# Tap-grouped hat chunks that load only the source columns within reach, with the hat buffers cleared beforehand

A Trainium2 kernel in raw Bass, reviewed for correctness before it was run.

## The reference

~~~python
import numpy as np
import jax
import jax.numpy as jnp
def _softmax(x, axis=-1):
    return jax.nn.softmax(x, axis=axis)
def _gelu(x):
    return jax.nn.gelu(x, approximate=True)
def _silu(x):
    return jax.nn.silu(x)
def _sigmoid(x):
    return jax.nn.sigmoid(x)
def _layernorm(x, axis=-1, eps=1e-05):
    m = jnp.mean(x, axis=axis, keepdims=True)
    v = jnp.var(x, axis=axis, keepdims=True)
    return (x - m) / jnp.sqrt(v + eps)
def _scatter_add(tgt, idx, src, axis=0):
    return tgt.at[idx].add(src)
def _segment_sum(src, seg, n):
    return jax.ops.segment_sum(src, seg, n)
kernel_name = 'mk_conv_preact_d2_conv_nchw256_r2_dc9fe8'
def setup_inputs(seed: int=0):
    np.random.seed(seed)
    _w = jnp.asarray
    def _rec_inputs():
        import jax
        import jax.numpy as jnp
        _gk = jax.random.key(seed)
        x = -0.000125 + 0.9999 * jax.random.normal(jax.random.fold_in(_gk, 1), (2, 128, 128, 128), jnp.float32)
        return x
    x = _rec_inputs()
    def _L0_conv_setup():
        import jax, jax.numpy as jnp
        import numpy as np
        B, N, D = (2, 128, 128)
        key = jax.random.key(seed)
        ks = jax.random.split(key, 9)
        s = 1.0 / np.sqrt(D)
        return {'pair_repr': jax.random.normal(ks[0], (B, N, N, D), dtype=jnp.float32), 'Wa': jax.random.uniform(ks[1], (D, D), jnp.float32, -s, s), 'ba': jax.random.uniform(ks[2], (D,), jnp.float32, -s, s), 'Wb': jax.random.uniform(ks[3], (D, D), jnp.float32, -s, s), 'bb': jax.random.uniform(ks[4], (D,), jnp.float32, -s, s), 'Wg': jax.random.uniform(ks[5], (D, D), jnp.float32, -s, s), 'bg': jax.random.uniform(ks[6], (D,), jnp.float32, -s, s), 'Wo': jax.random.uniform(ks[7], (D, D), jnp.float32, -s, s), 'bo': jax.random.uniform(ks[8], (D,), jnp.float32, -s, s)}
    _L0_conv_all = _L0_conv_setup()
    _L0_conv_in = {k: v for k, v in _L0_conv_all.items() if k in ('Wa', 'ba', 'Wb', 'bb', 'Wg', 'bg', 'Wo', 'bo')}
    del _L0_conv_all
    def _L1_conv_setup():
        import jax, jax.numpy as jnp
        import numpy as np
        B, C, O, H, W = (8, 128, 128, 32, 32)
        K = 3
        def _bilinear_gather(x, py, px):
            Bb, Cc, Hh, Ww = x.shape
            y0f = jnp.floor(py)
            x0f = jnp.floor(px)
            wy = (py - y0f).reshape(Bb, 1, -1)
            wx = (px - x0f).reshape(Bb, 1, -1)
            y0 = y0f.astype(jnp.int32)
            x0 = x0f.astype(jnp.int32)
            flat = x.reshape(Bb, Cc, Hh * Ww)
            def gather(yi, xi):
                valid = (yi >= 0) & (yi < Hh) & (xi >= 0) & (xi < Ww)
                yc = jnp.clip(yi, 0, Hh - 1)
                xc = jnp.clip(xi, 0, Ww - 1)
                idx = (yc * Ww + xc).reshape(Bb, 1, -1)
                g = jnp.take_along_axis(flat, jnp.broadcast_to(idx, (Bb, Cc, idx.shape[-1])), axis=2)
                return g * valid.reshape(Bb, 1, -1).astype(x.dtype)
            v00 = gather(y0, x0)
            v01 = gather(y0, x0 + 1)
            v10 = gather(y0 + 1, x0)
            v11 = gather(y0 + 1, x0 + 1)
            return v00 * (1 - wy) * (1 - wx) + v01 * (1 - wy) * wx + v10 * wy * (1 - wx) + v11 * wy * wx
        key = jax.random.key(seed)
        k1, k2, k3 = jax.random.split(key, 3)
        x = jax.random.normal(k1, (B, C, H, W), dtype=jnp.float32)
        w_off = jax.random.normal(k2, (2 * K * K, C, K, K), dtype=jnp.float32) * 0.01
        b_off = jnp.zeros((2 * K * K,), dtype=jnp.float32)
        bound = float(np.sqrt(6.0 / (C * K * K + O * K * K)))
        w_def = jax.random.uniform(k3, (O, C, K, K), dtype=jnp.float32, minval=-bound, maxval=bound)
        return {'x': x, 'w_off': w_off, 'b_off': b_off, 'w_def': w_def}
    _L1_conv_all = _L1_conv_setup()
    _L1_conv_in = {k: v for k, v in _L1_conv_all.items() if k in ('w_off', 'b_off', 'w_def')}
    del _L1_conv_all
    return {'x': x, 'L0_conv_Wa': _L0_conv_in['Wa'], 'L0_conv_ba': _L0_conv_in['ba'], 'L0_conv_Wb': _L0_conv_in['Wb'], 'L0_conv_bb': _L0_conv_in['bb'], 'L0_conv_Wg': _L0_conv_in['Wg'], 'L0_conv_bg': _L0_conv_in['bg'], 'L0_conv_Wo': _L0_conv_in['Wo'], 'L0_conv_bo': _L0_conv_in['bo'], 'L1_conv_w_off': _L1_conv_in['w_off'], 'L1_conv_b_off': _L1_conv_in['b_off'], 'L1_conv_w_def': _L1_conv_in['w_def']}
def reference(x, L0_conv_Wa, L0_conv_ba, L0_conv_Wb, L0_conv_bb, L0_conv_Wg, L0_conv_bg, L0_conv_Wo, L0_conv_bo, L1_conv_w_off, L1_conv_b_off, L1_conv_w_def):
    import jax
    import jax.numpy as jnp
    def _L0_conv_ref(pair_repr, Wa, ba, Wb, bb, Wg, bg, Wo, bo):
        import jax, jax.numpy as jnp
        import numpy as np
        B, N, D = (2, 128, 128)
        a = pair_repr @ Wa + ba
        b = pair_repr @ Wb + bb
        g = jax.nn.sigmoid(pair_repr @ Wg + bg)
        ab = jnp.einsum('bijk,bikl->bijl', a, b)
        return g * ab @ Wo + bo
    def _L1_conv_ref(x, w_off, b_off, w_def):
        import jax, jax.numpy as jnp
        import numpy as np
        B, C, O, H, W = (8, 128, 128, 32, 32)
        K = 3
        def _bilinear_gather(x, py, px):
            Bb, Cc, Hh, Ww = x.shape
            y0f = jnp.floor(py)
            x0f = jnp.floor(px)
            wy = (py - y0f).reshape(Bb, 1, -1)
            wx = (px - x0f).reshape(Bb, 1, -1)
            y0 = y0f.astype(jnp.int32)
            x0 = x0f.astype(jnp.int32)
            flat = x.reshape(Bb, Cc, Hh * Ww)
            def gather(yi, xi):
                valid = (yi >= 0) & (yi < Hh) & (xi >= 0) & (xi < Ww)
                yc = jnp.clip(yi, 0, Hh - 1)
                xc = jnp.clip(xi, 0, Ww - 1)
                idx = (yc * Ww + xc).reshape(Bb, 1, -1)
                g = jnp.take_along_axis(flat, jnp.broadcast_to(idx, (Bb, Cc, idx.shape[-1])), axis=2)
                return g * valid.reshape(Bb, 1, -1).astype(x.dtype)
            v00 = gather(y0, x0)
            v01 = gather(y0, x0 + 1)
            v10 = gather(y0 + 1, x0)
            v11 = gather(y0 + 1, x0 + 1)
            return v00 * (1 - wy) * (1 - wx) + v01 * (1 - wy) * wx + v10 * wy * (1 - wx) + v11 * wy * wx
        x = jax.nn.relu(x)
        offset = jax.lax.conv_general_dilated(x, w_off, (1, 1), ((1, 1), (1, 1)), dimension_numbers=('NCHW', 'OIHW', 'NCHW')) + b_off[None, :, None, None]
        Bb, Cc, Hh, Ww = x.shape
        Ho, Wo = (offset.shape[2], offset.shape[3])
        K2 = K * K
        off = offset.reshape(Bb, K2, 2, Ho, Wo)
        ky, kx = jnp.meshgrid(jnp.arange(K), jnp.arange(K), indexing='ij')
        ky = ky.reshape(-1).astype(x.dtype)
        kx = kx.reshape(-1).astype(x.dtype)
        base_y = jnp.arange(Ho, dtype=x.dtype)[None, :, None] - 1.0 + ky[:, None, None]
        base_x = jnp.arange(Wo, dtype=x.dtype)[None, None, :] - 1.0 + kx[:, None, None]
        py = base_y + off[:, :, 0]
        px = base_x + off[:, :, 1]
        samp = _bilinear_gather(x, py, px).reshape(Bb, Cc, K2, Ho, Wo)
        out = jnp.einsum('bckhw,ock->bohw', samp, w_def.reshape(w_def.shape[0], Cc, K2))
        return out
    def _gn(v, G=32, eps=1e-05):
        B_, C_, H_, W_ = v.shape
        g = v.reshape(B_, G, C_ // G, H_, W_)
        m = jnp.mean(g, axis=(2, 3, 4), keepdims=True)
        s = jnp.var(g, axis=(2, 3, 4), keepdims=True)
        return ((g - m) / jnp.sqrt(s + eps)).reshape(v.shape)
    def _ln_c(v, eps=1e-06):
        m = jnp.mean(v, axis=1, keepdims=True)
        s = jnp.var(v, axis=1, keepdims=True)
        return (v - m) / jnp.sqrt(s + eps)
    def _ln_t(v, eps=1e-05):
        m = jnp.mean(v, axis=-1, keepdims=True)
        s = jnp.var(v, axis=-1, keepdims=True)
        return (v - m) / jnp.sqrt(s + eps)
    def _to_tokens(v):
        B_, C_, H_, W_ = v.shape
        return v.reshape(B_, C_, H_ * W_).transpose(0, 2, 1)
    def _from_tokens(t, like):
        B_, C_, H_, W_ = like.shape
        return t.transpose(0, 2, 1).reshape(B_, C_, H_, W_)
    x = x + _L0_conv_ref(_gn(x), L0_conv_Wa, L0_conv_ba, L0_conv_Wb, L0_conv_bb, L0_conv_Wg, L0_conv_bg, L0_conv_Wo, L0_conv_bo)
    x = x + _L1_conv_ref(_gn(x), L1_conv_w_off, L1_conv_b_off, L1_conv_w_def)
    return x
_drawn_inputs = setup_inputs
def setup_inputs(seed=0):
    import zlib
    import numpy as np
    out = dict(_drawn_inputs(seed))
    spreads = {'L1_conv_b_off': (0.0, 0.1)}
    factors = {'L0_conv_bg': 3.142}
    for name, (base, spread) in spreads.items():
        noise = np.random.default_rng([zlib.crc32(name.encode()), seed]).standard_normal(out[name].shape)
        drawn = base * np.exp(spread * noise) if base else spread * noise
        out[name] = jnp.asarray(drawn.astype(out[name].dtype))
    for name, factor in factors.items():
        out[name] = (out[name] * factor).astype(out[name].dtype)
    return out
~~~

## The kernel before

This version passed the check below.

Parts that the change does not touch are left out, as marked.

~~~python
from contextlib import ExitStack
import concourse.bass as bass
from concourse import mybir
IMGS, CH, HH, WW = 2, 128, 128, 128
P = 128
GC = 4
GROUPS = IMGS * CH // GC
GPI = CH // GC
FG = GC * WW
TAPS, NOFF = 9, 18
REACH = 2
MARGIN = REACH + 1
BR, WC = 4, 6
BPI = HH // BR
BANDS = IMGS * BPI
WINDOWS = -(-WW // WC)
LASTC = WW - (WINDOWS - 1) * WC
SRC_R, SRC_C = BR + 2 * MARGIN, WC + 2 * MARGIN
WPIX = SRC_R * SRC_C
PADR = HH + 2 * MARGIN
PADC = (WINDOWS - 1) * WC + SRC_C
BW = BR * WW
PAIRS = WINDOWS // 2
TGROUPS = -(-WINDOWS // 4)
BELOW_ALL = -1e30
EPS = 1e-5
TINY = 1e-30
ALU = mybir.AluOpType
ACT = mybir.ActivationFunctionType
AX = mybir.AxisListType
F32 = mybir.dt.float32
BF16 = mybir.dt.bfloat16
F16 = mybir.dt.float16
I32 = mybir.dt.int32
PART0, PART1, PART2, CONE = 0, 32, 64, 96
CROWS = 4
Y_ROWS, X_ROWS = SRC_R * TAPS, SRC_C * TAPS
RAW_AT = 96
CONST_AT = RAW_AT + NOFF
SUM_ROWS = CONST_AT + 3
TROWS = 3
CHUNK = TROWS * BW
IN_OFF = 16 * 3
IN_SELECT, SELECT_STEPS = 16 * 9, 8
BAND_STEPS, ROW_STEPS = 12, 2 + 4 * TAPS
ABG_STEPS = 11
W_STEPS = 16
FINAL_STEPS = 14
KROWS = CONE + CROWS
AXIS_ROWS = 32
OWN = 3 * TAPS
PIXEL_SCALE, WEIGHT_TOP = 128.0, 8192.0
DEF, OFF = 0, 1
# ... lines 54 to 66 left out
def preact_conv_kernel(nc, x, Wa, ba, Wb, bb, Wg, bg, Wo, bo, w_off, b_off, w_def,
                       ident_d, group_mask_d, select_d, select_all_d, coords_d, out):
    with ExitStack() as ctx:
        def sb(name, shape, dt=F32):
            return ctx.enter_context(nc.sbuf_tensor(name, shape, dt))
        def sem(name):
            return ctx.enter_context(nc.semaphore(name))
        x1_pad = nc.dram_tensor("x1_pad", [IMGS, CH, PADR, PADC], F32, kind="Internal").ap()
        hat_rows = [nc.dram_tensor("hat_y", [2, TROWS, SRC_R, CHUNK], F32, kind="Internal").ap(),
                    nc.dram_tensor("hat_x", [2, TROWS, SRC_C, CHUNK], F32, kind="Internal").ap()]
        pairs = [ctx.enter_context(nc.psum_tensor(f"pair{i}", [P, 2, 512], F32)) for i in range(2)]
        bank = [pairs[0][:, 0], pairs[0][:, 1], pairs[1][:, 0], pairs[1][:, 1]]
        bank += [ctx.enter_context(nc.psum_tensor(f"bank{i}", [P, 512], F32))[:]
                 for i in range(4, 8)]
        XR, BATCH = 8, 4
# ... lines 82 to 109 left out
        XA = 6
        weights = sb("weights", [P, 2, TAPS, BW])
        xg = (weights[:, 1].rearrange("p k c -> p (k c)")[:, 0:XR * FG]
              .rearrange("p (s c) -> p s c", s=XR))
        st6 = sb("st6", [P, XR, 6])
# ... lines 115 to 117 left out
        dev, dev2, vare, rstd, nbias = (sb(n, [P, BR2, BATCH])
                                        for n in ("dev", "dev2", "vare", "rstd", "nbias"))
        z = sb("z", [P, 2, PADC, SRC_R])
        xT, aT, gT, bm, gated = (z[:].rearrange("p s w r -> p (s w r)")[:, i * FG:(i + 1) * FG]
                                 for i in range(5))
        x_bo = sb("x_bo", [P, 2, FG])
        hy_all, hx_all = (sb(n, [P, TAPS, BW]) for n in ("hy_all", "hx_all"))
        hy_flat, hx_flat = (t[:].rearrange("p k c -> p (k c)") for t in (hy_all, hx_all))
        x1g = (hy_flat[:, 0:BATCH * GC * PADC]
               .rearrange("p (s f w) -> p s f w", s=BATCH, f=GC))
        pad_rows = hx_flat[:, 0:MARGIN * PADC]
        s6 = sb("s6", [P, BATCH, 6])
        mv1 = sb("mv1", [P, BR2, BATCH, 2])
        mv2 = sb("mv2", [P, GROUPS, 2])
        mg2 = sb("mg2", [P, GROUPS, 2])
        devs = sb("devs", [P, GROUPS])
        devs2 = sb("devs2", [P, GROUPS])
        vare2 = sb("vare2", [P, GROUPS])
        picked = sb("picked", [P, 2, IMGS, GPI])
        stats_c = sb("stats_c", [P, 2, IMGS])
        norm_c = sb("norm_c", [P, 2, IMGS])
        norm_band = sb("norm_band", [P, 2, IMGS, BPI])
        raw = sb("raw", [P, 2, SRC_R * PADC])
        z_hi, z_lo = (sb(n, [P, WW + 2, BR + 2], F16) for n in ("z_hi", "z_lo"))
        offs4 = sb("offs4", [P, BW])
        farthest = sb("farthest", [P, BANDS])
        dist = sb("dist", [P, 2, BW])
        hats = sb("hats", [P, 2, BW])
        w_work = [weights[:, 0].rearrange("p k c -> p (k c)")[:, 0:TAPS * P],
                  weights[:, 0].rearrange("p k c -> p (k c)")[:, TAPS * P:TAPS * (P + NOFF)]]
        w_flat = [w_defs[:].rearrange("p k c -> p (k c)"),
                  w_offs[:].rearrange("p k c -> p (k c)")]
        w_split = [w_work[0].rearrange("p (k c) -> p k c", k=TAPS),
                   w_work[1].rearrange("p (k c) -> p k c", k=TAPS)]
        w_his, w_los = ([both[0][:], both[1][:, :, 0:NOFF]]
                        for both in ((w_hi, woff_hi), (w_lo, woff_lo)))
        zT = sb("zT", [WPIX, 2, WINDOWS, P])
        samples_hi, samples_lo = (sb(n, [P, 2, TAPS, BW], F16)
                                  for n in ("samples_hi", "samples_lo"))
        res = x_bo
        y = sb("y", [P, 2, BW])
        select_all = sb("select_all", [P, NOFF, P], BF16)
        far_band = sb("far_band", [BANDS, 1])
        far_any = sb("far_any", [1, 1])
# ... lines 162 to 167 left out
        parts = sb("parts", [P, BW], BF16)
        offs, rest = hy_all[0:NOFF, 0], hy_all[0:NOFF, 1]
        row_in, row_z, row_zT = (hy_all[:, 2, i * P:(i + 1) * P] for i in range(3))
        far_dist, far_hats, far_weights = hx_all[:, 0:2], hx_all[:, 2:4], weights[:, 1, 0]
        samples = weights[:, 0]
        in_f32 = sem("in_f32")
        in_off = sem("in_off")
# ... lines 175 to 180 left out
        x_in = [sem(f"x_in{s}") for s in range(XR)]
        x1_out = [sem(f"x1_out{s}") for s in range(BATCH)]
        pad_set = sem("pad_set")
        pad_out = sem("pad_out")
        bn_done = sem("bn_done")
        mv_ready = sem("mv_ready")
# ... lines 187 to 207 left out
        gated_ready = sem("gated_ready")
        o_done = sem("o_done")
        xbo_ready = sem("xbo_ready")
        x1_ready = sem("x1_ready")
        bn2_done = sem("bn2_done")
        mv1_ready = sem("mv1_ready")
        mv2_ready = sem("mv2_ready")
        final = sem("final")
        raw_in = [sem(f"raw_in{s}") for s in range(2)]
        res_in = [sem(f"res_in{s}") for s in range(2)]
        z_ready = sem("z_ready")
        z_hi_ready = sem("z_hi_ready")
        z_lo_ready = sem("z_lo_ready")
        off_done = sem("off_done")
        off_evicted = sem("off_evicted")
        located = sem("located")
        dist_ready = sem("dist_ready")
        reached = sem("reached")
        hat_out = [sem(f"hat_out{s}") for s in range(2)]
        hat_in = [sem(f"hat_in{g}") for g in range(TROWS)]
        hats_ready = sem("hats_ready")
        weights_ready = sem("weights_ready")
        z_turned = sem("z_turned")
        zT_a = sem("zT_a")
        zT_v = sem("zT_v")
        sampled = sem("sampled")
        samples_ready = sem("samples_ready")
        lows_ready = sem("lows_ready")
        scaling = sem("scaling")
        conv_done = sem("conv_done")
        y_ready = sem("y_ready")
        y_out = [sem(f"y_out{s}") for s in range(2)]
        far_step = sem("far_step")
        flags_ready = sem("flags_ready")
        waits_taken = sem("waits_taken")
        band_row_set = sem("band_row_set")
        g_raw_in, g_row_in, g_res_in, g_y_out = (sem(f"g_{n}") for n in ("raw_in", "row_in",
                                                                         "res_in", "y_out"))
        g_off_done, g_row_turned, g_coord_done, g_sampled, g_conv_done = (
            sem(f"g_{n}") for n in ("off_done", "row_turned", "coord_done", "sampled", "conv_done"))
        g_step, g_z_ready, g_coords_ready, g_row_ready, g_zT_ready = (
            sem(f"g_{n}") for n in ("step", "z_ready", "coords_ready", "row_ready", "zT_ready"))
        g_weights_ready, g_added, g_y_ready = (
# ... lines 251 to 253 left out
        def general(eng, band, per_band, at_start=None, before_image=None, before_band=None):
            eng.wait_ge(flags_ready, 2)
            needed = eng.value_load(any_flag[:], min_val=0, max_val=1)
            with eng.If(needed != 0):
                if at_start:
                    at_start()
                with eng.Fori(0, IMGS) as img:
                    if before_image:
                        before_image()
# ... lines 263 to 275 left out
        def batch_ahead(g, s):
            if s % BATCH != 2:
                return None
            if isinstance(g, int):
                c = g // BATCH + 1
                return (c, c % BR2) if c < GROUPS // BATCH else None
            return ((g - s) // BATCH + s // BATCH + 1, (s // BATCH + 1) % BR2)
        B_T, B_A, B_B, B_G, B_AB, B_O, B_ST, B_W = range(8)
        B_OFF, B_CONV, B_ZT, B_S = 2, 3, (4, 5), (6, 7)
# ... lines 285 to 289 left out
        def sampled_pair(b):
            return bank[B_S[b]][:, 0:TAPS * 2 * WC * BR].rearrange("p (k c) -> p k c", k=TAPS)
        ORDER = [(step[0], int(step[1:])) for step in (
            "k0 O0 s0 s1 Q0 k1 s2 T0 k2 s3 H0 T1 T2 k3 s4 T3 s5 T4 k4 T5 c0 s6 c1 z0 k5 s7 "
# ... lines 294 to 308 left out
        def _(sp):
# ... lines 310 to 315 left out
            for g in range(BATCH):
                load_x(g, g)
            for dst, src in ((w_abg[:, 0], Wa), (w_abg[:, 1], Wb), (w_abg[:, 2], Wg), (w_o[:], Wo),
                             (bias_a[:], ba.rearrange("(p a) -> p a", a=1)),
                             (bias_g[:], bg.rearrange("(p a) -> p a", a=1)),
                             (row_b[:], bb.rearrange("(a p) -> a p", a=1)),
                             (row_o[:], bo.rearrange("(a p) -> a p", a=1)),
                             (ident[:], ident_d), (group_mask[:], group_mask_d)):
                sp.dma_start(dst, src).then_inc(in_f32, 16)
            for g in range(BATCH, XR):
                load_x(g, g)
            sp.dma_start(w_offs[:], w_off).then_inc(in_off, 16)
            sp.wait_ge(const_set, 7)
            sp.dma_start(bias_off[0:NOFF, :],
                         b_off.rearrange("(p a) -> p a", a=1)).then_inc(in_off, 16)
            sp.dma_start(parts[CONE:KROWS, :], coords_d).then_inc(in_off, 16)
            sp.dma_start(w_defs[:], w_def).then_inc(in_def, 16)
            sp.dma_start(select_all[:], select_all_d).then_inc(in_def, 16)
            sp.wait_ge(select_set, 2)
            sp.dma_start(ramps[CONST_AT:SUM_ROWS, :], coords_d[0:3]).then_inc(in_select, 16)
            for axis, size in enumerate((SRC_R, SRC_C)):
                used = size * TAPS
                sp.dma_start(chosen[CONST_AT + 1 + axis:CONST_AT + 2 + axis, axis, 0:used],
                             coords_d[0:1, 0:used]).then_inc(in_select, 16)
                for g in range(TROWS):
                    at = g * TROWS * size
                    sp.dma_start(
                        chosen[CONST_AT:CONST_AT + 1, axis, at:at + TROWS * size]
                        .rearrange("p (o k) -> p o k", k=TROWS),
                        select_d[axis * AXIS_ROWS + OWN:axis * AXIS_ROWS + OWN + 1,
                                 g * TROWS:(g + 1) * TROWS, :]
                        .rearrange("p k (c r) -> p c r k", r=SRC_R)
                        [:, 0:(1, SRC_C)[axis], 0:(SRC_R, 1)[axis], :]
                        .rearrange("p c r k -> p (c r) k"),
                        allow_slow_non_contiguous=True).then_inc(in_select, 16)
            sp.wait_ge(pad_set, 1)
            for b in range(IMGS):
                for r in (0, PADR - MARGIN):
                    sp.dma_start(x1_pad[b, :, r:r + MARGIN, :].rearrange("c r w -> c (r w)"),
                                 pad_rows).then_inc(pad_out, 16)
            def store_x1(g, s):
                wait(sp, x1_ready, g + 1)
                sp.dma_start(x1_groups[bass.ds(g, 1), MARGIN:MARGIN + HH]
                             .rearrange("g r f w -> (g r) f w"),
                             x1g[:, s % BATCH]).then_inc(x1_out[s % BATCH], 16)
            def group(g, s):
                if isinstance(g, int) and g == 5:
                    sp.wait_ge(select_set, SELECT_STEPS - 1)
                    sp.dma_start(chosen[RAW_AT:RAW_AT + NOFF], chosen[0:NOFF]
                                 ).then_inc(in_select, 16)
                if not isinstance(g, int) or g + XR < GROUPS:
                    load_x(g + XR, s)
                if not isinstance(g, int) or g > 0:
                    store_x1(g - 1, (s - 1) % XR)
            over(sp, XR, XR, GROUPS, XR, group)
            store_x1(GROUPS - 1, (GROUPS - 1) % XR)
            for s in range(BATCH):
                sp.wait_ge(x1_out[s], 16 * GROUPS // BATCH)
            sp.wait_ge(pad_out, 16 * 2 * IMGS)
            def load_raw(n, s):
                wait(sp, z_ready, n - 1)
                sp.dma_start(raw[:, s, :],
                             x1_pad[bass.ds(n // BPI, 1), :, bass.ds(n % BPI * BR, SRC_R), :]
                             .rearrange("b c r w -> (b c) (r w)")).then_inc(raw_in[s], 16)
            def load_res(n, s):
                wait(sp, y_ready, n - 1)
                sp.dma_start(res[:, s, :].rearrange("p (r w) -> p r w", r=BR),
                             x1_pad[bass.ds(n // BPI, 1), :, bass.ds(n % BPI * BR + MARGIN, BR),
                                    MARGIN:MARGIN + WW]
                             .rearrange("b c r w -> (b c) r w")).then_inc(res_in[s], 16)
            def store_y(n, s):
                wait(sp, y_ready, n + 1)
                sp.dma_start(out_v[bass.ds(n // BPI, 1), :, bass.ds(n % BPI * BW, BW)]
                             .rearrange("b c q -> (b c) q"), y[:, s, :]).then_inc(y_out[s], 16)
            def spread_hats(n, s):
                sp.wait_ge(hat_out[s], landed(n, s, 32))
                for g in range(TROWS):
                    wait(sp, weights_ready, TAPS * (n - 1) + TROWS * (g + 1))
                    rows = [hat_rows[0][s, g].rearrange("(o r) c -> o r c", o=1),
                            hat_rows[1][s, g].rearrange("(r o) c -> r o c", o=1)]
                    for dst, src in zip((hy_flat, hx_flat), rows):
                        sp.dma_start(dst[0:WPIX, g * CHUNK:(g + 1) * CHUNK],
                                     src.broadcast_to([SRC_C, SRC_R, CHUNK])
                                     ).then_inc(hat_in[g], 16)
            load_raw(0, 0)
            load_raw(1, 1)
            load_raw(2, 0)
            spread_hats(0, 0)
            load_raw(3, 1)
            spread_hats(1, 1)
            def band(n, s):
                known = isinstance(n, int)
                if not known or n + 4 < BANDS:
                    load_raw(n + 4, s)
                if not known or n >= 2:
                    store_y(n - 2, s)
                if not known or n < BANDS:
                    load_res(n, s)
                if not known or n + 2 < BANDS:
                    spread_hats(n + 2, s)
            over(sp, 2, 6, BANDS + 2, 2, band)
            for s in range(2):
                sp.wait_ge(y_out[s], 16 * BANDS // 2)
            def far_band_io(img, b, n):
                sp.dma_start(raw[:, 0, :], x1_pad[bass.ds(img, 1), :, bass.ds(b * BR, SRC_R), :]
                             .rearrange("b c r w -> (b c) (r w)")).then_inc(g_raw_in, 16)
                sp.dma_start(res[:, 0, :].rearrange("p (r w) -> p r w", r=BR),
                             x1_pad[bass.ds(img, 1), :, bass.ds(b * BR + MARGIN, BR),
                                    MARGIN:MARGIN + WW]
# ... lines 425 to 438 left out
        def _(pe):
# ... lines 440 to 486 left out
            def group(g, s):
# ... lines 488 to 491 left out
                for b, j in ((B_A, 0), (B_G, 2)):
                    nc.tensor.matmul(bank[b], w_abg_hi[:, j], xT_hi[:], start=True, stop=False)
                    nc.tensor.matmul(bank[b], w_abg_lo[:, j], xT_hi[:], start=False, stop=False)
                if not known or g + 1 < GROUPS:
                    turn(g + 1, (s + 1) % XR)
                pe.wait_ge(xT_lo_ready, g + 1)
# ... lines 498 to 532 left out
                elif known and g == 6:
                    pe.wait_ge(scaling, 6)
                    nc.tensor.matmul(bank[B_W][:, 0:2], ones_row[:], w_top[:], start=True,
                                     stop=True).then_inc(scaling, 1)
            over(pe, XR, XR, GROUPS, XR, group)
            gate(GROUPS - 1)
            pe.wait_ge(mv2_ready, GROUPS)
            nc.tensor.matmul(bank[B_ST][:, 0:2 * GROUPS], average[:],
                             mv2[:].rearrange("p g k -> p (g k)"), start=True,
                             stop=True).then_inc(final, 1)
            pe.wait_ge(final, 4)
            nc.tensor.matmul(bank[B_ST][:, 2 * GROUPS:3 * GROUPS], average[:], devs2[:],
                             start=True, stop=True).then_inc(final, 1)
            def conv(n, u, k):
# ... lines 547 to 672 left out
        def _(act):
# ... lines 674 to 737 left out
            def store_hats(n, u, _):
                wait(act, hats_ready, n + 1)
                for axis, rows in enumerate((Y_ROWS, X_ROWS)):
                    act.dma_start(hat_rows[axis][u].rearrange("g r (k c) -> (g r k) c", k=TROWS),
                                  hats[0:rows, axis, :]).then_inc(hat_out[u], 16)
            def copy_samples(n, u, p):
                b = (PAIRS * u + p) % 2
                wait(act, sampled, PAIRS * n + p + 1)
                if p == 0:
                    wait(act, conv_done, n - 1)
                c0, c1 = 2 * p * WC * BR, min(2 * (p + 1) * WC * BR, BW)
                nc.scalar.activation(samples_hi[:, u, :, c0:c1], sampled_pair(b)[:, :, 0:c1 - c0],
                                     ACT.Copy, scale=PIXEL_SCALE).then_inc(samples_ready, 1)
            def copy_windows(n, u, g):
# ... lines 752 to 757 left out
                nc.scalar.copy(zT[:, u, 4 * g:4 * g + c, :].rearrange("p w c -> p (w c)"),
                               bank[B_ZT[0]][0:WPIX, 0:c * P]).then_inc(zT_a, 1)
            def prologue():
                act.wait_ge(select_set, SELECT_STEPS)
# ... lines 762 to 780 left out
        def _(dve):
# ... lines 782 to 815 left out
            def add_x(g, s):
# ... lines 817 to 819 left out
                if isinstance(g, int):
                    wait(dve, x1_out[r], 16 * (g // BATCH))
                else:
                    dve.wait_ge(x1_out[r], (g - r) * (16 // BATCH))
                h = x1g[:, r, :, MARGIN:MARGIN + WW]
                nc.vector.tensor_tensor(
# ... lines 826 to 866 left out
            def scale_weights(g):
                if g == 2:
                    dve.wait_ge(in_def, 32)
                    dve.wait_ge(in_off, IN_OFF)
                    for j in (DEF, OFF):
                        nc.vector.scalar_tensor_tensor(
                            out=w_work[j], in0=w_flat[j], scalar=-1.0, in1=w_flat[j],
                            op0=ALU.mult, op1=ALU.max).then_inc(scaling, 1)
                elif g == 3:
                    dve.wait_ge(scaling, 2)
                    for j in (DEF, OFF):
                        nc.vector.tensor_reduce(w_most[:, j:j + 1], w_work[j], AX.X,
                                                ALU.max).then_inc(scaling, 1)
                elif g == 4:
                    dve.wait_ge(select_set, 2)
                    for axis, size in enumerate((SRC_R, SRC_C)):
                        for t in range(TROWS):
                            at = t * TROWS * size
                            ins = nc.vector.tensor_copy(
                                chosen[0:RAW_AT, axis, at:at + TROWS * size]
                                .rearrange("p (o k) -> p o k", k=TROWS),
                                select_all[0:RAW_AT, 2 * t * TROWS:2 * (t + 1) * TROWS, 0:size]
                                .rearrange("p (k d) o -> p d o k", d=2)[:, axis])
                        ins.then_inc(select_set, 1)
                    for q in range(0, RAW_AT, 32):
                        nc.vector.tensor_copy(chosen[q:q + 32, 0, RAW_AT:RAW_AT + NOFF],
                                              ident[q:q + 32, q:q + NOFF]).then_inc(select_set, 1)
                elif g == 5:
                    dve.wait_ge(scaling, 5)
                    nc.vector.tensor_reduce(
                        w_top[:], bank[B_W][0:1, 0:2 * P].rearrange("p (j c) -> p j c", j=2),
                        AX.X, ALU.max).then_inc(scaling, 1)
                elif g == 6:
                    dve.wait_ge(in_select, IN_SELECT + 16)
                    nc.vector.tensor_copy(select[:], chosen[0:SUM_ROWS])
                    nc.vector.tensor_copy(offs4[RAW_AT:SUM_ROWS, :],
                                          ramps[RAW_AT:SUM_ROWS, :]).then_inc(select_set, 1)
                elif g == 7:
                    dve.wait_ge(scaling, 7)
                    nc.vector.tensor_scalar(w_top_all[:], bank[B_W][:, 0:2], TINY, None,
                                            ALU.max).then_inc(scaling, 1)
            for g in range(XA):
                row_stats(g, g)
                dve.wait_ge(bn_done, g + 1)
# ... lines 911 to 933 left out
            def group(g, s):
                known = isinstance(g, int)
                ahead = not known or g + XA < GROUPS
                t = (s + XA) % XR
                behind = not known or g > 0
# ... lines 939 to 943 left out
                nc.vector.scalar_tensor_tensor(
                    out=bm[:].rearrange("p (f l) -> p f l", f=GC),
                    in0=bank[B_B].rearrange("p (f l) -> p f l", f=GC),
                    scalar=abg_unscale[:, 1:2],
                    in1=all_b[:].rearrange("p (f l) -> p f l", f=1).broadcast_to([P, GC, P]),
                    op0=ALU.mult, op1=ALU.add).then_inc(bm_ready, 1)
                if ahead:
# ... lines 951 to 974 left out
                if known:
                    scale_weights(g)
            over(dve, XR, XR, GROUPS, XR, group)
            last = (GROUPS - 1, (GROUPS - 1) % XR)
            add_x(*last)
            dve.wait_ge(bn2_done, GROUPS)
            x1_means(*last)
            keep_x1_means(*last)
            dve.wait_ge(final, 1)
            nc.vector.tensor_copy(mg2[:].rearrange("p g k -> p (g k)"),
                                  bank[B_ST][:, 0:2 * GROUPS]).then_inc(final, 1)
            dve.wait_ge(final, 2)
            nc.vector.tensor_tensor(devs[:], mv2[:, :, 0], mg2[:, :, 0],
# ... lines 988 to 991 left out
            nc.vector.scalar_tensor_tensor(
                out=vare2[:], in0=bank[B_ST][:, 2 * GROUPS:3 * GROUPS], scalar=EPS,
                in1=mg2[:, :, 1], op0=ALU.add, op1=ALU.add).then_inc(final, 1)
            dve.wait_ge(final, 6)
            for j, per_group in enumerate((vare2[:], mg2[:, :, 0])):
                nc.vector.tensor_tensor(
                    picked[:, j], per_group.rearrange("p (b g) -> p b g", b=IMGS),
                    group_mask[:].rearrange("p (b g) -> p b g", b=1)
                    .broadcast_to([P, IMGS, GPI]), ALU.mult).then_inc(final, 1)
            dve.wait_ge(final, 8)
            for j in range(2):
                nc.vector.tensor_reduce(stats_c[:, j, :], picked[:, j], AX.X,
                                        ALU.add).then_inc(final, 1)
            dve.wait_ge(final, 11)
            nc.vector.scalar_tensor_tensor(
                out=norm_c[:, 1, :], in0=stats_c[:, 1, :], scalar=-1.0, in1=norm_c[:, 0, :],
                op0=ALU.mult, op1=ALU.mult).then_inc(final, 1)
            dve.wait_ge(final, 12)
            for j in range(2):
                nc.vector.tensor_copy(
                    norm_band[:, j],
                    norm_c[:, j, :].rearrange("p (b n) -> p b n", n=1)
                    .broadcast_to([P, IMGS, BPI])).then_inc(final, 1)
            def make_hats(n, u, _):
                dve.wait_ge(dist_ready, n + 1)
                if not isinstance(n, int) or n > 0:
                    dve.wait_ge(hat_out[1 - u], landed(n - 1, 1 - u, 32))
                nc.vector.tensor_scalar(hats[:], dist[:], -1.0, 0.0, ALU.add,
                                        ALU.min).then_inc(hats_ready, 1)
                nc.vector.tensor_reduce(farthest[RAW_AT:CONST_AT, bass.ds(n, 1)],
                                        dist[RAW_AT:CONST_AT, 0, :], AX.X,
                                        ALU.max).then_inc(reached, 1)
            def copy_samples_lo(n, u, p):
                b = (PAIRS * u + p) % 2
                wait(dve, samples_ready, PAIRS * n + p + 1)
                if p == 0:
                    wait(dve, conv_done, n - 1)
                c0, c1 = 2 * p * WC * BR, min(2 * (p + 1) * WC * BR, BW)
                nc.vector.scalar_tensor_tensor(
                    out=samples_lo[:, u, :, c0:c1], in0=sampled_pair(b)[:, :, 0:c1 - c0],
                    scalar=PIXEL_SCALE, in1=samples_hi[:, u, :, c0:c1],
                    op0=ALU.mult, op1=ALU.subtract).then_inc(lows_ready, 1)
            def split_z(n, u, _):
                dve.wait_ge(z_hi_ready, n + 1)
                nc.vector.scalar_tensor_tensor(
# ... lines 1037 to 1040 left out
            def copy_windows(n, u, g):
# ... lines 1042 to 1047 left out
                nc.vector.tensor_copy(zT[:, u, 4 * g:4 * g + c, :].rearrange("p w c -> p (w c)"),
                                      bank[B_ZT[1]][0:WPIX, 0:c * P]).then_inc(zT_v, 1)
            def add_x1(n, u, k):
                if k < TAPS - 1:
# ... lines 1052 to 1085 left out
            nc.vector.tensor_reduce(far_any[:], bank[B_OFF][0:1, 0:BANDS], AX.X,
                                    ALU.max).then_inc(far_step, 1)
            nc.vector.tensor_scalar(flags[:], bank[B_OFF][0:1, 0:BANDS], float(REACH),
                                    None, ALU.is_gt).then_inc(flags_ready, 1)
            dve.wait_ge(far_step, 5)
            nc.vector.tensor_scalar(any_flag[:], far_any[:], float(REACH), None,
                                    ALU.is_gt).then_inc(flags_ready, 1)
            def free_row():
# ... lines 1094 to 1102 left out
            def far_band_weights(img, b, n):
# ... lines 1104 to 1113 left out
                nc.vector.tensor_scalar(
                    z[:, 0], raw[:, 0, :].rearrange("p (r w) -> p w r", r=SRC_R), 0.0, None,
                    ALU.max).then_inc(g_z_ready, 1)
                dve.wait_ge(g_off_done, n + 1)
# ... lines 1118 to 1172 left out
            general(dve, far_band_weights,
# ... lines 1174 to 1176 left out
                    free_row, first_row, next_row)
        @block.gpsimd
        def _(pool):
            pool.wait_ge(const_set, 3)
            def inverse_root(c, s):
                pool.wait_ge(vare_ready, c + 1)
                nc.gpsimd.tensor_tensor(rstd[:, s], vare[:, s], minus_half[:, 0:BATCH],
                                        ALU.pow).then_inc(rstd_ready, 1)
            inverse_root(0, 0)
            pool.wait_ge(rows_copied, 1)
            pool.wait_ge(const_set, 7)
            pool.wait_ge(abg, 6)
            nc.gpsimd.tensor_tensor(abg_scale[:], abg_top_all[:], minus_one[:],
                                    ALU.pow).then_inc(abg, 1)
            def low_x(g):
                wait(pool, xT_hi_ready, g + 1)
                nc.gpsimd.tensor_tensor(xT_lo[:], xT[:], xT_hi[:],
                                        ALU.subtract).then_inc(xT_lo_ready, 1)
            low_x(0)
            def group(g, s):
                if not isinstance(g, int) or g + 1 < GROUPS:
                    low_x(g + 1)
                if isinstance(g, int):
# ... lines 1200 to 1202 left out
                wait(pool, x1_ready, g - 1)
                nc.gpsimd.tensor_tensor(
                    x_bo[:, s % 2, :].rearrange("p (f w) -> p f w", f=GC),
                    xg[:, s, :].rearrange("p (f w) -> p f w", f=GC),
                    all_o[:].rearrange("p (f l) -> p f l", f=1).broadcast_to([P, GC, P]),
                    ALU.add).then_inc(xbo_ready, 1)
                if batch_ahead(g, s):
                    inverse_root(*batch_ahead(g, s))
                step = g - (GROUPS - XR) if isinstance(g, int) else None
                if step == 0:
                    pool.wait_ge(scaling, 8)
                    nc.gpsimd.tensor_tensor(w_scale[:], w_top_all[:], minus_one[:, 0:2],
                                            ALU.pow).then_inc(scaling, 1)
                elif step == 1:
                    pool.wait_ge(scaling, 9)
                    for j in (DEF, OFF):
                        nc.gpsimd.tensor_scalar(
                            w_work[j], w_flat[j], w_scale[:, j:j + 1], WEIGHT_TOP,
                            ALU.mult, ALU.mult).then_inc(scaling, 1)
                elif step == 2:
                    pool.wait_ge(scaling, 11)
                    for j in (DEF, OFF):
                        nc.gpsimd.tensor_copy(w_his[j], w_split[j]).then_inc(scaling, 1)
                elif step == 3:
                    pool.wait_ge(scaling, 13)
                    for j in (DEF, OFF):
                        nc.gpsimd.tensor_tensor(w_los[j], w_split[j], w_his[j],
                                                ALU.subtract).then_inc(scaling, 1)
                    nc.gpsimd.tensor_scalar(
                        unscale[:], w_top_all[:], 1 / (PIXEL_SCALE * WEIGHT_TOP), None,
                        ALU.mult).then_inc(scaling, 1)
            over(pool, XR, XR, GROUPS, XR, group)
            pool.wait_ge(final, 10)
            nc.gpsimd.tensor_tensor(norm_c[:, 0, :], stats_c[:, 0, :], minus_half[:, 0:IMGS],
                                    ALU.pow).then_inc(final, 1)
            def weigh(n, u, k):
                if k % TROWS == 0:
                    pool.wait_ge(hat_in[k // TROWS], 32 * n + 32)
                if k == 0:
                    wait(pool, sampled, PAIRS * (n - 1))
                nc.gpsimd.tensor_tensor(weights[0:WPIX, u, k, :], hy_all[0:WPIX, k, :],
                                        hx_all[0:WPIX, k, :], ALU.mult).then_inc(weights_ready, 1)
            def prologue():
                for k in range(TAPS):
                    weigh(0, 0, k)
            bands(pool, {"k": weigh}, prologue)
def kernel(x, L0_conv_Wa, L0_conv_ba, L0_conv_Wb, L0_conv_bb, L0_conv_Wg, L0_conv_bg, L0_conv_Wo,
           L0_conv_bo, L1_conv_w_off, L1_conv_b_off, L1_conv_w_def):
    import ml_dtypes
    import numpy as np
    import concourse.bacc as bacc
    from concourse.bass_utils import run_bass_kernel_spmd
    chan = np.arange(CH)
    group_mask = (chan[:, None] // GC == np.arange(GPI)[None]).astype(np.float32)
    select = np.zeros((2 * AXIS_ROWS, TAPS, WPIX), np.float32)
    select_all = np.zeros((P, NOFF, P), np.float32)
    q = np.arange(WPIX)
    for k in range(TAPS):
        for d in range(2):
            j = 2 * k + d
            for p, part in enumerate((PART0, PART1, PART2)):
                select[d * AXIS_ROWS + p * TAPS + k, k] = 1
                select_all[part + j, j] = 1
            shift = (k // 3, k % 3)[d]
            own = (q % SRC_R, q // SRC_R)[d]
            select[d * AXIS_ROWS + OWN, k] = REACH + shift - own
            select[d * AXIS_ROWS + OWN + 1, k] = 1
            select_all[CONE, j] = (0, -1)[d] + shift - (0, 1)[d] * np.arange(P)
            select_all[CONE + (1, 3)[d], j] = 1
    w, r = np.divmod(np.arange(BW), BR)
    coords = np.stack([np.ones(BW), r, w % WC, w]).astype(ml_dtypes.bfloat16)
    arrays = {
        "x": x, "Wa": L0_conv_Wa, "ba": L0_conv_ba, "Wb": L0_conv_Wb, "bb": L0_conv_bb,
# ... lines 1276 to 1280 left out
        "select": select.astype(ml_dtypes.bfloat16),
        "select_all": select_all.astype(ml_dtypes.bfloat16), "coords": coords,
    }
    arrays = {f"in_{n}": np.ascontiguousarray(a) for n, a in arrays.items()}
    nc = bacc.Bacc("TRN2", target_bir_lowering=False, num_devices=1)
    args = [nc.dram_tensor(n, a.shape, mybir.dt.from_np(a.dtype), kind="ExternalInput").ap()
            for n, a in arrays.items()]
    out = nc.dram_tensor("out", (IMGS, CH, HH, WW), F32, kind="ExternalOutput").ap()
# ... lines 1289 to 1291 left out
~~~

## The change

The taps of a band are regrouped so that each of the three hat chunks holds the taps of one kernel column. A chunk's x hats can then be nonzero only in `NEAR_C = WC + 2 * REACH` neighbouring source columns, so the broadcast DMAs write 100 partitions instead of 120. The partitions that are no longer written are set to zero once, after the first phase has released `hx_flat` and `hy_flat`. GpSimd puts each product back at its natural tap index, so the sampling matmuls and the convolution stay as they were.

~~~diff
--- before.py
+++ after.py
@@ -15,8 +15,9 @@
 BANDS = IMGS * BPI
 WINDOWS = -(-WW // WC)
 LASTC = WW - (WINDOWS - 1) * WC
 SRC_R, SRC_C = BR + 2 * MARGIN, WC + 2 * MARGIN
+NEAR_C = WC + 2 * REACH
 WPIX = SRC_R * SRC_C
 PADR = HH + 2 * MARGIN
 PADC = (WINDOWS - 1) * WC + SRC_C
 BW = BR * WW
@@ -225,8 +226,9 @@
         reached = sem("reached")
         hat_out = [sem(f"hat_out{s}") for s in range(2)]
         hat_in = [sem(f"hat_in{g}") for g in range(TROWS)]
         hats_ready = sem("hats_ready")
+        hats_cleared = sem("hats_cleared")
         weights_ready = sem("weights_ready")
         z_turned = sem("z_turned")
         zT_a = sem("zT_a")
         zT_v = sem("zT_v")
@@ -341,12 +343,11 @@
                     at = g * TROWS * size
                     sp.dma_start(
                         chosen[CONST_AT:CONST_AT + 1, axis, at:at + TROWS * size]
                         .rearrange("p (o k) -> p o k", k=TROWS),
-                        select_d[axis * AXIS_ROWS + OWN:axis * AXIS_ROWS + OWN + 1,
-                                 g * TROWS:(g + 1) * TROWS, :]
-                        .rearrange("p k (c r) -> p c r k", r=SRC_R)
-                        [:, 0:(1, SRC_C)[axis], 0:(SRC_R, 1)[axis], :]
+                        select_d[axis * AXIS_ROWS + OWN:axis * AXIS_ROWS + OWN + 1]
+                        .rearrange("p (k g) (c r) -> p g c r k", g=TROWS, r=SRC_R)
+                        [:, g, 0:(1, SRC_C)[axis], 0:(SRC_R, 1)[axis], :]
                         .rearrange("p c r k -> p (c r) k"),
                         allow_slow_non_contiguous=True).then_inc(in_select, 16)
             sp.wait_ge(pad_set, 1)
             for b in range(IMGS):
@@ -391,16 +392,18 @@
                 sp.wait_ge(hat_out[s], landed(n, s, 32))
                 for g in range(TROWS):
                     wait(sp, weights_ready, TAPS * (n - 1) + TROWS * (g + 1))
                     rows = [hat_rows[0][s, g].rearrange("(o r) c -> o r c", o=1),
-                            hat_rows[1][s, g].rearrange("(r o) c -> r o c", o=1)]
+                            hat_rows[1][s, g, g:g + NEAR_C].rearrange("(r o) c -> r o c", o=1)]
                     for dst, src in zip((hy_flat, hx_flat), rows):
-                        sp.dma_start(dst[0:WPIX, g * CHUNK:(g + 1) * CHUNK],
-                                     src.broadcast_to([SRC_C, SRC_R, CHUNK])
+                        sp.dma_start(dst[g * SRC_R:(g + NEAR_C) * SRC_R,
+                                         g * CHUNK:(g + 1) * CHUNK],
+                                     src.broadcast_to([NEAR_C, SRC_R, CHUNK])
                                      ).then_inc(hat_in[g], 16)
             load_raw(0, 0)
             load_raw(1, 1)
             load_raw(2, 0)
+            sp.wait_ge(hats_cleared, 2)
             spread_hats(0, 0)
             load_raw(3, 1)
             spread_hats(1, 1)
             def band(n, s):
@@ -884,10 +887,10 @@
                             at = t * TROWS * size
                             ins = nc.vector.tensor_copy(
                                 chosen[0:RAW_AT, axis, at:at + TROWS * size]
                                 .rearrange("p (o k) -> p o k", k=TROWS),
-                                select_all[0:RAW_AT, 2 * t * TROWS:2 * (t + 1) * TROWS, 0:size]
-                                .rearrange("p (k d) o -> p d o k", d=2)[:, axis])
+                                select_all[0:RAW_AT, :, 0:size]
+                                .rearrange("p (k g d) o -> p g d o k", g=TROWS, d=2)[:, t, axis])
                         ins.then_inc(select_set, 1)
                     for q in range(0, RAW_AT, 32):
                         nc.vector.tensor_copy(chosen[q:q + 32, 0, RAW_AT:RAW_AT + NOFF],
                                               ident[q:q + 32, q:q + NOFF]).then_inc(select_set, 1)
@@ -1011,8 +1014,13 @@
                 nc.vector.tensor_copy(
                     norm_band[:, j],
                     norm_c[:, j, :].rearrange("p (b n) -> p b n", n=1)
                     .broadcast_to([P, IMGS, BPI])).then_inc(final, 1)
+            dve.wait_ge(pad_out, 16 * 2 * IMGS)
+            nc.vector.memset(hx_flat, 0.0).then_inc(hats_cleared, 1)
+            for r in range(BATCH):
+                dve.wait_ge(x1_out[r], 16 * GROUPS // BATCH)
+            nc.vector.memset(hy_flat, 0.0).then_inc(hats_cleared, 1)
             def make_hats(n, u, _):
                 dve.wait_ge(dist_ready, n + 1)
                 if not isinstance(n, int) or n > 0:
                     dve.wait_ge(hat_out[1 - u], landed(n - 1, 1 - u, 32))
@@ -1239,9 +1247,10 @@
                 if k % TROWS == 0:
                     pool.wait_ge(hat_in[k // TROWS], 32 * n + 32)
                 if k == 0:
                     wait(pool, sampled, PAIRS * (n - 1))
-                nc.gpsimd.tensor_tensor(weights[0:WPIX, u, k, :], hy_all[0:WPIX, k, :],
+                tap = k % TROWS * TROWS + k // TROWS
+                nc.gpsimd.tensor_tensor(weights[0:WPIX, u, tap, :], hy_all[0:WPIX, k, :],
                                         hx_all[0:WPIX, k, :], ALU.mult).then_inc(weights_ready, 1)
             def prologue():
                 for k in range(TAPS):
                     weigh(0, 0, k)
~~~

## The check

The check is the build for the chip, then a run in the instruction-level simulator with its race detector on. The run must end, and the outputs must be finite and agree with the reference within bounds. The ways it can end:

A. it passes
B. a data race: two accesses to the same memory (SBUF, PSUM or DRAM) that nothing orders, a PSUM bank conflict among them
C. a semaphore race: a wait that different increments can meet, or an increment or clear that is not ordered with a wait and can change what the wait sees
D. deadlock or hang: instructions wait on each other for ever, whether the build finds the cycle, the simulator stops, or the run times out
E. NaN or inf turns up in an output or on the way
F. wrong values: finite, but they differ from the reference by more than the check allows
G. a read of memory that was never written or still holds another tile's data, or an access out of bounds
H. the build refuses the kernel: no space, an operand or instruction that the hardware rules do not allow, or a check of the builder such as low-precision accumulation
I. the chip stops the program with an error

## The review, before the run

**Tap order (F).** Natural tap is 3·ky + kx.
- The `chosen` copy uses `"p (k g d) o -> p g d o k"` with `[:, t, axis]`. Chunk t, position k therefore selects row 2·(3k+t)+axis, the tap with kx = t.
- The constants from `select_d` use `"p (k g) (c r) -> p g c r k"` with index `g`, which gives the same order. Both slices keep their old `[o, k]` shape.
- `store_hats` writes rows as `(g r k)`, so chunk g, position j of `hy_all` and `hx_all` is tap 3j+g.
- `tap = k % TROWS * TROWS + k // TROWS` gives 0,3,6,1,4,7,2,5,8 for k = 0..8, which matches.
- The raw-offset block uses the identity at `RAW_AT` and is not permuted. The far path is not given permuted data: `select_all` and `coords_d` are unchanged.

**Column range (F).** In source coordinates a sample sits at wc + kx + 2 + off, with wc in 0..5. For |off| ≤ 2 this lies in [kx, kx+9].
- That is ten columns, exactly `g:g + NEAR_C`. Column kx+10 has distance at least 1, so its hat is 0.
- Partition is c·10 + r. Destinations 0:100, 10:110 and 20:120 all fit in `WPIX` = 120.
- Source `[10, 10, 1536]` and destination `[100, 1536]` have equal sizes, in the same form as the earlier 12×10 case.
- Larger offsets set the flag through `ALU.is_gt` against `REACH`, and the general path handles them. Typical offsets have a spread near 0.26, so few or none should get there.

**Unwritten partitions (E, G).** GpSimd still reads `hy_all[0:WPIX, k, :]` and `hx_all[0:WPIX, k, :]`. The 20 partitions a chunk skips hold the memset zeros in both operands, giving 0·0. No band DMA writes them later. The far-path views of these buffers are used only after the band loop.

**Clearing against earlier users (B).**
- `pad_rows` in `hx_flat` is read by four DMAs. DVE waits `pad_out` ≥ 16·2·2 = 64, which is all of them.
- `x1g` in `hy_flat` is read by 64 stores over four semaphores, 16 stores each, so 256 per slot. DVE waits `16 * GROUPS // BATCH` = 256 on each.
- DVE's own statistics reads were closed by `dve.wait_ge(bn2_done, GROUPS)`.

**Clearing against later users (B).** The chain is memset, `hats_cleared`, `sp.wait_ge(hats_cleared, 2)`, the spread DMAs, `hat_in`, then GpSimd. The bytes that only the memset wrote are ordered through the same chain. Every later spread follows on SP in program order.

**Reuse of chunks and weights (B).** `weights_ready` still counts in k order, and chunk g is still read by k = 3g..3g+2. The SP wait `TAPS * (n - 1) + TROWS * (g + 1)` remains exact. Only the written column in `weights` moves. The `sampled` wait at k = 0 covers the whole slot. A sampling matmul covers all nine taps, so it has to wait for all nine; that wait is in an omitted line. `xg` and `w_work` were finished before the first product.

**Semaphores (C).** `hats_cleared` gets two increments from DVE and is waited at 2, and no clear is visible. The 32 per chunk and band on `hat_in`, and `IN_SELECT` = 9 DMAs, are unchanged. The new DVE waits on `pad_out` and `x1_out` are for full totals.

**Deadlock (D).** DVE's new waits depend only on SP DMAs issued before SP reaches `load_raw`. The last `store_x1` needs `x1_ready` = 64, which `add_x(*last)` raises earlier on DVE. SP waits for `z_ready` in `load_raw(2, 0)` before `hats_cleared`, but DVE reaches the memsets without waiting for SP there. There is no cycle.

**Build rules (H).** Compute operands still start at partition 0 or keep their earlier starts. Partition starts of 10 and 20 occur only in DMAs. No SBUF is added, and one semaphore is.

**Least trusted place.** The memsets come earlier than the first spread used to. An alias of `hx_all` or `hy_all` in an omitted line, live between the statistics and band 0, would be zeroed. No shown view is live there: `x1g` and `pad_rows` are drained, and the others belong to the far path.

Chances: A 0.87, B 0.04, C 0.01, D 0.02, E 0.01, F 0.03, G 0.01, H 0.01, I 0.00.

Forecast: A

## The result

The version passed the check. It also gave the right result on a Trainium2 chip.

## An earlier try

An earlier version of this change read memory that it had not written, or went out of bounds:

~~~text
RuntimeError: Attempt to read data for sbuf tensor hy_all (id: 57) accessed memory that's partially uninitialized
~~~

From that version to this one:

~~~diff
--- before.py
+++ after.py
@@ -221,19 +221,19 @@
         z_lo_ready = sem("z_lo_ready")
         off_done = sem("off_done")
         off_evicted = sem("off_evicted")
         located = sem("located")
         dist_ready = sem("dist_ready")
         reached = sem("reached")
         hat_out = [sem(f"hat_out{s}") for s in range(2)]
         hat_in = [sem(f"hat_in{g}") for g in range(TROWS)]
         hats_ready = sem("hats_ready")
-        hx_cleared = sem("hx_cleared")
+        hats_cleared = sem("hats_cleared")
         weights_ready = sem("weights_ready")
         z_turned = sem("z_turned")
         zT_a = sem("zT_a")
         zT_v = sem("zT_v")
         sampled = sem("sampled")
         samples_ready = sem("samples_ready")
         lows_ready = sem("lows_ready")
         scaling = sem("scaling")
         conv_done = sem("conv_done")
@@ -396,19 +396,19 @@
                             hat_rows[1][s, g, g:g + NEAR_C].rearrange("(r o) c -> r o c", o=1)]
                     for dst, src in zip((hy_flat, hx_flat), rows):
                         sp.dma_start(dst[g * SRC_R:(g + NEAR_C) * SRC_R,
                                          g * CHUNK:(g + 1) * CHUNK],
                                      src.broadcast_to([NEAR_C, SRC_R, CHUNK])
                                      ).then_inc(hat_in[g], 16)
             load_raw(0, 0)
             load_raw(1, 1)
             load_raw(2, 0)
-            sp.wait_ge(hx_cleared, 1)
+            sp.wait_ge(hats_cleared, 2)
             spread_hats(0, 0)
             load_raw(3, 1)
             spread_hats(1, 1)
             def band(n, s):
                 known = isinstance(n, int)
                 if not known or n + 4 < BANDS:
                     load_raw(n + 4, s)
                 if not known or n >= 2:
                     store_y(n - 2, s)
@@ -1010,19 +1010,22 @@
                 out=norm_c[:, 1, :], in0=stats_c[:, 1, :], scalar=-1.0, in1=norm_c[:, 0, :],
                 op0=ALU.mult, op1=ALU.mult).then_inc(final, 1)
             dve.wait_ge(final, 12)
             for j in range(2):
                 nc.vector.tensor_copy(
                     norm_band[:, j],
                     norm_c[:, j, :].rearrange("p (b n) -> p b n", n=1)
                     .broadcast_to([P, IMGS, BPI])).then_inc(final, 1)
             dve.wait_ge(pad_out, 16 * 2 * IMGS)
-            nc.vector.memset(hx_flat, 0.0).then_inc(hx_cleared, 1)
+            nc.vector.memset(hx_flat, 0.0).then_inc(hats_cleared, 1)
+            for r in range(BATCH):
+                dve.wait_ge(x1_out[r], 16 * GROUPS // BATCH)
+            nc.vector.memset(hy_flat, 0.0).then_inc(hats_cleared, 1)
             def make_hats(n, u, _):
                 dve.wait_ge(dist_ready, n + 1)
                 if not isinstance(n, int) or n > 0:
                     dve.wait_ge(hat_out[1 - u], landed(n - 1, 1 - u, 32))
                 nc.vector.tensor_scalar(hats[:], dist[:], -1.0, 0.0, ALU.add,
                                         ALU.min).then_inc(hats_ready, 1)
                 nc.vector.tensor_reduce(farthest[RAW_AT:CONST_AT, bass.ds(n, 1)],
                                         dist[RAW_AT:CONST_AT, 0, :], AX.X,
                                         ALU.max).then_inc(reached, 1)
~~~

## Which parts matter

Each of these was run through the same check:

- the change without its part at lines 345 to 398 (from `select_d[axis * AXIS_ROWS + OWN:axis * AXIS_ROWS + OWN + 1,`) of the kernel before: gave wrong values ("output 0 (2, 128, 128, 128): relative error 3.020e-01 (under 2e-2 is asked for); farthest at (0, 46, 89, 26): 1.9714462757110596 for -0.7386729121208191")
- the change without its part at lines 1015 to 1243 (from `def make_hats(n, u, _):`) of the kernel before: deadlocked ("DeadlockException: Deadlock detected! / simulate(): machine quiescent with 21 timeline(s) still parked — deadlock: /   core 0 I-1916: parked on SemWait { wait: SyncWait { sync_type: semaphore, id: 172, ant_name: Some("weights_ready"), wait_mode: sem_ge_imm, wait_value: Some(9), wait_reg: None }, receive_overhead_ns: 12 }")

## Why

**Every partition that is read has been written.** Each chunk's DMAs now reach only `dst[g * SRC_R:(g + NEAR_C) * SRC_R, ...]`, that is partitions 0–99, 10–109 and 20–119. GpSimd still reads `hy_all[0:WPIX, k, :]` and `hx_all[0:WPIX, k, :]`, 120 partitions. The narrowing applies to both destinations in `zip((hy_flat, hx_flat), rows)`, so both buffers need a clear.

The earlier try cleared only `hx_flat` and stopped with "sbuf tensor hy_all (id: 57) accessed memory that's partially uninitialized". Zero x hats do not help there, because the multiply still reads its y operand. `x1g` takes only the first 4·4·138 = 2208 of the 4608 columns of `hy_flat`. Chunk 1 runs over columns 1536–3071 and chunk 2 over 3072–4607. In the lines shown, their skipped partitions from column 2208 on had no writer before the fast path. The second memset closes this.

**The clears follow the last earlier readers.** Four padding DMAs read `pad_rows`, and `dve.wait_ge(pad_out, 16 * 2 * IMGS)` asks for all 64 increments. Each `x1g` slot is stored 16 times, and the wait for `16 * GROUPS // BATCH` = 256 on each of the four semaphores covers every store. Dropping all four `x1_out` waits would let the second memset write over bytes that a store may still be reading (not run).

**The clears come before the spreads.** DVE increments `hats_cleared` at each memset, and SP waits for 2 before `spread_hats(0, 0)`. GpSimd then waits for `hat_in`. A second path, which rests on DVE's program order, exists through `make_hats`, which stands after the memsets on DVE, then `hats_ready`, ACT's stores and `hat_out`. The SP wait goes in after line 402 of the kernel before, outside both parts that were left out in the runs above, so no run shown settles whether the wait is strictly needed.

**Taps agree in four places.** Chunk g, position j must mean tap 3j+g in the coefficient copy, in the `select_d` constants, in the column window and in the product's index. The first two use `(k g d)` and `(k g)`, and `tap = k % TROWS * TROWS + k // TROWS` returns the product to natural order.

Without the part at lines 345 to 398 the constants keep the order 3g+j while the coefficients use 3j+g. Taps 0, 4 and 8 agree, and the other six get their row and column shifts exchanged. The relative error of 3.020e-01 fits this, although that part also holds the narrowing.

**The window is wide enough.** With window column wc in 0..5, kernel column kx and |off| ≤ 2, the source coordinate wc + kx + 2 + off lies in [kx, kx+9]. Those are the ten columns `g:g + NEAR_C`. Under the old grouping one chunk would mix three values of kx, and ten columns could not serve it (not run).

**No cycle.** On DVE the memsets stand before the band work. Their waits need only SP's padding and x1 stores, which SP issues before `load_raw(0, 0)`. SP's `hats_cleared` wait comes later and needs only those memsets.

The run without lines 1015 to 1243 removed both memsets. SP then has no source for `sp.wait_ge(hats_cleared, 2)`, which stands before `spread_hats(0, 0)`. No spread raises `hat_in`, GpSimd's first `weigh` cannot start, and the timeline printed is parked on `weights_ready` at 9. The message does not name its engine.

**Not settled.** That run also removed the `tap` line, so the permutation of the output was not tested by itself. Wrong counts in the new DVE waits were not run either.

## On a chip

This version also gave the right result on a Trainium2 chip, but one correct run does not show that every order holds under other timings; nothing shown tests that. The DVE waits on `pad_out` and `x1_out` rest on a full DMA count meaning that the transfer is over, as the Trainium skill's page "DMA: Bandwidth & Descriptors" states. Whether writing 100 partitions in place of 120 saves time is left open, since no timing is shown.

## The review in hindsight

The forecast was right. The deciding step was "The 20 partitions a chunk skips hold the memset zeros in both operands, giving 0·0". It set the narrowed DMA destinations against the unchanged `0:WPIX` reads for both tensors, and the earlier try failed on exactly that point for `hy_all`.

The tap section, which traced one order through the copy, the constants, the stores and the output index, is borne out by the wrong values seen when the constants keep the old order. The review also inferred a wait for all nine products in an omitted line. The timeline parked on `weights_ready` with value 9 fits that, though its engine is not named.

One small omission: the review gave only the `hats_cleared` chain for clear against spread. It did not note the second path through `hats_ready` and `hat_out`, which is visible in `make_hats`, `store_hats` and `spread_hats`. This did not affect the forecast. The aliases it listed as least trusted caused no fault.

## What to carry to other kernels

When a load is narrowed to fewer partitions, compare its new range with every reader's range for each operand, and initialise whatever the readers still touch. A zero in one factor does not excuse reading unwritten memory through the other. When an index order is changed, carry it through every table that uses it: here constants left in the old order passed the build and gave wrong values. A wait added for a new clear must stay paired with the clear's increments, because a wait left without its source deadlocks.
